# A change to a kernel

A Trainium2 kernel in raw Bass. Each change is traced through the code before it is run; then its result is given, and at the end why.

## The inputs

From the reference program:

~~~python
kernel_name = 'mk_seq_postln_d1_jaxref_r8_62df2b'
~~~

The reference program's inputs, by name, type and shape:

~~~text
L0_attn_x: float32 [2, 2048, 128]
L0_attn_Wq: float32 [4, 128, 128]
L0_attn_bq: float32 [4, 128]
L0_attn_Wk: float32 [4, 128, 128]
L0_attn_bk: float32 [4, 128]
L0_attn_Wv: float32 [4, 128, 128]
L0_attn_bv: float32 [4, 128]
L0_attn_Wo: float32 [4, 128, 128]
L0_attn_bo: float32 [4, 128]
L0_attn_ln1_s: float32 [4, 128]
L0_attn_ln1_b: float32 [4, 128]
L0_attn_W1: float32 [4, 128, 512]
L0_attn_b1: float32 [4, 512]
L0_attn_W2: float32 [4, 512, 128]
L0_attn_b2: float32 [4, 128]
L0_attn_ln2_s: float32 [4, 128]
L0_attn_ln2_b: float32 [4, 128]
L0_ffn_W_fc: float32 [512, 128]
L0_ffn_ln_w: float32 [512]
L0_ffn_ln_b: float32 [512]
L0_ffn_W_proj: float32 [128, 512]
~~~

## The kernel

This version passes the check below. Parts that the changes do not touch are left out, as marked.

~~~python
from contextlib import ExitStack
import concourse.bass as bass
from concourse import mybir
P = 128
LAYERS = 4
BATCHES = 2
SEQ = 2048
TOKENS = BATCHES * SEQ
BANK = 512
PAIR = 2 * BANK
PAIRS = TOKENS // PAIR
PAIRS_PER_BATCH = PAIRS // BATCHES
FF = 512
FT = FF // P
ROW = 128
ROWS_PER_PAIR = PAIR // ROW
ROWS = PAIRS_PER_BATCH * ROWS_PER_PAIR
STEPS = LAYERS * BATCHES
LOW = 32
ZEPS = 1e-6
BLOCK_EPS = 1e-6
OUTER_EPS = 1e-5
F32 = mybir.dt.float32
F32R = mybir.dt.float32r
I32 = mybir.dt.int32
ALU = mybir.AluOpType
ACT = mybir.ActivationFunctionType
AX = mybir.AxisListType
WQ, WK, WV, WO, W1, W2 = 0, P, 2 * P, 3 * P, 4 * P, 4 * P + FF
PAR = W2 + FF
BQ, BK, BV, BO, LN1S, LN1B = range(6)
B2, LN2S, LN2B = range(3)
NATT, NOUT = 6, 3
LAYER_COLS = PAR + NATT + NOUT + FT
QKV = 3 * P
RSQRT_STEPS = 9
FOLD_STEPS = 7
RING = 4
ORDER = [("k", 0), ("v", 0), ("q", 0), ("k", 1), ("v", 1), ("q", 1), ("f", 0), ("fold", 0), ("o", 0), ("o", 1),
         ("f", 1), ("c1", 0), ("c2", 0), ("c1", 1), None, ("v1", 0), ("v1", 1), ("r1", 0),
         None, ("r1", 1), ("h", 0, 0), None, ("h", 0, 1), None, ("h", 0, 2), ("h", 0, 3), ("c2", 1), ("r2", 0),
         ("h", 1, 0), ("v2", 1), ("h", 1, 1), ("h", 1, 2), ("h", 1, 3), None, None, ("r2", 1)]
assert len(ORDER) % RING == 0
OF_STEP_BEFORE = ("f", "c2", "v2", "r2")
HIDDEN = [[("h", p, j) for j in range(FT)] for p in range(PAIRS)]
TURNS = [("f2", 2), ("f2+", 2), ("cx", 0), ("cx", 1), ("f2", 3), ("f2+", 3), ("vx", 0), ("c2", 2), ("c2", 3),
         ("rx", 0), ("rx", 1), ("v2", 1)] + HIDDEN[0] + HIDDEN[1]
TURNS += [("r2", 2), ("r2", 3), ("f", 0), ("f+", 0), ("cx", 2), ("cx", 3), ("g", 0), ("vx", 1), ("g", 1), ("f", 1),
          ("rx", 2), ("rx", 3), ("f+", 1), ("rf", 0)] + HIDDEN[2]
TURNS += [("rf", 1)] + HIDDEN[3] + [("cz", 0), ("g", 2), ("f", 2), ("f+", 2), ("rf", 2), ("g", 3), ("f", 3), ("f+", 3)]
TURNS += [("rf", 3), ("cz", 1), ("vz", 0), ("cz", 2), ("cz", 3), ("rz", 0), ("rz", 1), ("vz", 1), ("rz", 2), ("rz", 3)]
LAST = [key for key in TURNS if key[0][-1] != "+"]
def build(nc, x_in, layers_in, fc_in, proj_in, ffn_ln_in, out):
    with ExitStack() as ctx:
        def sb(name, shape, dt=F32):
            return ctx.enter_context(nc.sbuf_tensor(name, shape, dt))
        def sem(name):
            return ctx.enter_context(nc.semaphore(name))
        x = sb("x", [P, TOKENS])
        xh = sb("xh", [P, TOKENS], F32R)
        xl = sb("xl", [P, TOKENS], F32R)
        y = sb("y", [P, TOKENS])
        s = y
        yc = sb("yc", [P, TOKENS])
        h = sb("h", [P, 2, FT * PAIR])
        sq1 = sb("sq1", [P, 2, PAIR])
        sq2 = sb("sq2", [P, 2, PAIR])
        a1 = sb("a1", [P, 2, PAIR])
        a2 = sb("a2", [P, 2, PAIR])
        kw = sb("kw", [P, 2, PAIR])
        qw = sb("qw", [P, 2, PAIR])
        kk = sb("kk", [P, 2, PAIR])
        raw = sb("raw", [P, LAYER_COLS])
        wh = sb("wh", [P, QKV + FF], F32R)
        wl = sb("wl", [P, QKV + FF], F32R)
        w2 = sb("w2", [P, FF])
        wo = sb("wo", [P, P])
        wo_kv = sb("wo_kv", [P, P])
        att = sb("att", [P, NATT])
        outp = sb("outp", [P, NOUT])
        b1 = sb("b1", [P, FT])
        minus_b = sb("minus_b", [P, 2])
        b_plus = sb("b_plus", [P, 2])
        ksum = sb("ksum", [P, PAIRS_PER_BATCH])
        kvsum = sb("kvsum", [P, PAIRS_PER_BATCH])
        fold = sb("fold", [P, FOLD_STEPS])
        bias_o = sb("bias_o", [P, 1])
        vv = sb("vv", [ROWS, ROW])
        tf = sb("tf", [ROWS, ROW])
        ry = sb("ry", [ROWS, ROW])
        mu = sb("mu", [ROWS, ROW])
        rr1 = sb("rr1", [LOW + ROWS, ROW], F32R)
        rr2 = sb("rr2", [LOW + ROWS_PER_PAIR, 2, ROW], F32R)
        rr3 = sb("rr3", [LOW + ROWS, ROW], F32R)
        center = sb("center", [P, P], F32R)
        slide = sb("slide", [P, 2 * ROWS - 1])
        slide_ff = sb("slide_ff", [P, 2 * ROWS - 1])
        ones = sb("ones", [P, P])
        ones_ff = sb("ones_ff", [P, P])
        pick = sb("pick", [LOW + ROWS, ROWS, P], F32R)
        fc = sq2[:, 0, 0:FF]
        proj = sq2[:, 0, FF:2 * FF]
        tern = sq2[:, 1, 0:FF]
        ffn_norm = sb("ffn_norm", [P, 2 * FT])
        tfc = sb("tfc", [P, FF], F32R)
        pw = sb("pw", [P, FF])
        gam = sb("gam", [P, 2, 4])
        cb = sb("cb", [P, 1])
        tile = [ctx.enter_context(nc.psum_tensor(f"tile{n}", [P, PAIR], F32)) for n in range(RING)]
        att_in, w_in, ffn_in, stored = (sem(n) for n in ("att_in", "w_in", "ffn_in", "stored"))
        x_loaded = [sem(f"x_loaded_{p}") for p in range(PAIRS)]
        x_again = [sem(f"x_again_{n}") for n in range(BATCHES)]
        const_ready, zero_ready, g_part = (sem(n) for n in ("const_ready", "zero_ready", "g_part"))
        k_mm, v_mm, q_mm, fold_mm, o_mm, h_mm, f_mm, gam_mm, cb_mm, pw_mm, rf_mm, g_mm = (
            sem(n) for n in ("k_mm", "v_mm", "q_mm", "fold_mm", "o_mm", "h_mm", "f_mm", "gam_mm", "cb_mm", "pw_mm",
                             "rf_mm", "g_mm"))
        k_neg, k_exp, q_exp, s_ln, s_ready, o_once, o_ready, f_ready, h_ready, g_sq, p_out = (
            sem(n) for n in ("k_neg", "k_exp", "q_exp", "s_ln", "s_ready", "o_once", "o_ready", "f_ready", "h_ready",
                             "g_sq", "p_out"))
        att_ready, w_hi, w_lo, w1_hi, w1_lo, w2_ready, b_ready = (
            sem(n) for n in ("att_ready", "w_hi", "w_lo", "w1_hi", "w1_lo", "w2_ready", "b_ready"))
        k_round, k_ready, kv_ready, q_neg, q_round, q_max, folded, bias_ready = (
# ... lines 123 to 131 left out
        def cols(n, p):
            return slice(n * SEQ + p * PAIR, n * SEQ + (p + 1) * PAIR)
        def bank_cols(n, p, at, width):
            return slice(n * SEQ + p * PAIR + at, n * SEQ + p * PAIR + at + width)
        def ge(eng, sem, value):
            if not isinstance(value, int) or value > 0:
                eng.wait_ge(sem, value)
        def slot_of(key):
            return ORDER.index(key) % RING
        def last_slot_of(key):
            return LAST.index(key) % RING
        def reader(t, key):
            kind, p = key[0], key[1]
            of_t = 2 * t + p + 1
            of_b = 2 * (t - 1) + p + 1
            return {
                "k": (k_ready, of_t), "v": (kv_ready, of_t), "q": (q_max, of_t), "o": (o_once, of_t),
                "fold": (bias_ready, t + 1), "h": (h_ready, 2 * FT * t + p * FT + key[-1] + 1),
                "c1": (yc_ready["1"], of_t), "v1": (rsqrt["1"], (of_t - 1) * RSQRT_STEPS + 1),
                "r1": (x_norm["1"], 3 * t + 2 + p), "f": (f_ready, of_b), "c2": (yc_ready["2"], of_b),
                "v2": (rsqrt["2"], (t - 1) * RSQRT_STEPS + 1), "r2": (x_norm["2"], of_b),
            }[kind]
        def last_reader(key):
            kind, p = key[0], key[1]
            if kind == "h":
                return h_ready, 2 * FT * STEPS + p * FT + key[-1] + 1
            if kind[0] in "cvr" and kind[1] in "2xz":
                k = kind[1]
                first = 2 * STEPS - PAIRS if k == "2" else 0
                calls = STEPS - 1 if k == "2" else p
                return {"c": (yc_ready[k], first + p + 1), "v": (rsqrt[k], calls * RSQRT_STEPS + 1),
                        "r": (x_norm[k], first + p + 1)}[kind[0]]
            return {"f2": (f_ready, 2 * STEPS - PAIRS + p + 1), "f": (p_out, p + 1), "rf": (y_step, p + 1),
                    "g": (moment, 3 * p + 2)}[kind]
        block = ctx.enter_context(nc.Block())
        @block.sync
        def _(sp):
            def load_x(p):
                sp.dma_start(x[:, p * PAIR:(p + 1) * PAIR], x_in[:, p * PAIR:(p + 1) * PAIR]).then_inc(x_loaded[p], 16)
            sp.dma_start(raw[:, 0:W1], layers_in[0][:, 0:W1]).then_inc(att_in, 16)
            sp.dma_start(raw[:, PAR:], layers_in[0][:, PAR:]).then_inc(att_in, 16)
# ... lines 173 to 186 left out
            for p in range(PAIRS):
                sp.wait_ge(x_norm["z"], p + 1)
                sp.dma_start(out[:, p * PAIR:(p + 1) * PAIR], x[:, p * PAIR:(p + 1) * PAIR]).then_inc(stored, 16)
            sp.wait_ge(stored, 16 * PAIRS)
        @block.gpsimd
        def _(pool):
# ... lines 193 to 219 left out
            def low_sums(n, done):
                for p in range(PAIRS_PER_BATCH):
                    c = cols(n, p)
                    pool.wait_ge(y_hi["2"], done + p + 1)
                    pool.tensor_tensor(xl[:, c], y[:, c], xh[:, c].bitcast(F32), ALU.subtract).then_inc(y_lo["2"], 1)
            def low_parts(n, t):
                low_sums(n, 2 * (t - 1))
                for p in range(PAIRS_PER_BATCH):
                    pool.wait_ge(x_new["2"], 2 * (t - 1) + p + 1)
                    pool.tensor_tensor(xl[:, cols(n, p)], x[:, cols(n, p)], xh[:, cols(n, p)].bitcast(F32),
                                       ALU.subtract).then_inc(x_lo["2"], 1)
            with pool.Fori(0, LAYERS - 1) as i:
                low_parts(0, 2 * i + 1)
                low_parts(1, 2 * i + 2)
            low_sums(0, 2 * (STEPS - 2))
            low_sums(1, 2 * (STEPS - 1))
            for p in range(PAIRS):
                pool.wait_ge(h_ready, 2 * FT * STEPS + p * FT + 2)
                if p >= 2:
                    pool.wait_ge(g_mm, 2 * (p - 1))
                pool.tensor_tensor(kw[:, p % 2, :], h[:, p % 2, 0:PAIR], h[:, p % 2, PAIR:2 * PAIR],
                                   ALU.add).then_inc(g_part, 1)
                for j in range(2, FT):
                    pool.wait_ge(h_ready, 2 * FT * STEPS + p * FT + j + 1)
                    pool.wait_ge(g_part, p * (FT - 1) + j - 1)
                    pool.tensor_tensor(kw[:, p % 2, :], kw[:, p % 2, :], h[:, p % 2, j * PAIR:(j + 1) * PAIR],
                                       ALU.add).then_inc(g_part, 1)
        @block.scalar
        def _(act):
            def squares(k, slot, n, p, done, reuse=None):
                act.wait_ge(c_mm[k], done + 1)
                if reuse is not None:
                    act.wait_ge(var_mm[k], reuse)
                act.activation(squares_of[k][:, p, :], tile[slot][:, :], ACT.Square).then_inc(sq_ready[k], 1)
                act.activation(yc[:, cols(n, p)], tile[slot][:, :], ACT.Copy).then_inc(yc_ready[k], 1)
            def step(t, n, layer, attend=True, left=True):
                def exps(p):
                    m = 2 * t + p
                    act.wait_ge(k_mm, m + 1)
                    act.activation(kw[:, p, :], tile[slot_of(("k", p))][:, :], ACT.Relu, bias=minus_b[:, 1:2],
                                   scale=-1.0).then_inc(k_neg, 1)
                    act.wait_ge(k_neg, m + 1)
                    act.activation(kw[:, p, :], kw[:, p, :], ACT.Exp, scale=-1.0).then_inc(k_exp, 1)
                    act.wait_ge(q_mm, m + 1)
                    act.activation(qw[:, p, :], tile[slot_of(("q", p))][:, :], ACT.Relu, bias=minus_b[:, 0:1],
                                   scale=-1.0).then_inc(q_neg, 1)
                    act.wait_ge(q_neg, m + 1)
                    act.activation(qw[:, p, :], qw[:, p, :], ACT.Exp, scale=-1.0).then_inc(q_exp, 1)
                def shares(p):
                    act.wait_ge(folded, t * FOLD_STEPS + 3)
                    act.wait_ge(q_max, 2 * t + p + 1)
                    act.activation(s[:, cols(n, p)], s[:, cols(n, p)], ACT.Ln, bias=1.0,
                                   scale=fold[:, 2:3]).then_inc(s_ln, 1)
                def shares_out(p):
                    act.wait_ge(s_ln, 2 * t + p + 1)
                    act.activation(s[:, cols(n, p)], s[:, cols(n, p)], ACT.Exp, scale=-1.0).then_inc(s_ready, 1)
                if attend:
                    act.preload_act_table_set("natural_log_exp_and_others")
                    act.wait_ge(b_ready, 2 * (layer + 1))
                    exps(0)
                    exps(1)
                    shares(0)
                    shares_out(0)
                    shares(1)
                    shares_out(1)
                def fed(p):
                    act.wait_ge(f_mm, 2 * (t - 1) + p + 1)
                    act.activation(a2[:, p, :], tile[slot_of(("f", p))][:, :], ACT.Gelu_apprx_tanh,
                                   bias=outp[:, B2:B2 + 1]).then_inc(f_ready, 1)
                def up(p, js):
                    for j in js:
                        act.wait_ge(h_mm, 2 * FT * t + p * FT + j + 1)
                        act.activation(h[:, p, j * PAIR:(j + 1) * PAIR], tile[slot_of(("h", p, j))][:, :],
                                       ACT.Gelu_apprx_tanh, bias=b1[:, j:j + 1]).then_inc(h_ready, 1)
                if left:
                    fed(0)
                if attend:
                    act.wait_ge(bias_ready, t + 1)
                    for p in range(2):
                        act.wait_ge(o_mm, 2 * t + p + 1)
                        act.activation(a1[:, p, :], tile[slot_of(("o", p))][:, :], ACT.Gelu_apprx_tanh,
                                       bias=bias_o[:, 0:1]).then_inc(o_once, 1)
                        act.wait_ge(o_once, 2 * t + p + 1)
                        act.activation(a1[:, p, :], a1[:, p, :], ACT.Gelu_apprx_tanh).then_inc(o_ready, 1)
                squares("1", slot_of(("c1", 0)), n, 0, 2 * t)
                if left:
                    squares("2", slot_of(("c2", 0)), 1 - n, 0, 2 * (t - 1))
                squares("1", slot_of(("c1", 1)), n, 1, 2 * t + 1)
                def first_high(p, at, width, turn):
                    c = bank_cols(n, p, at, width)
                    act.wait_ge(x_norm["1"], 3 * t + turn + 1)
                    act.activation(xh[:, c], yc[:, c], ACT.Identity, bias=att[:, LN1B:LN1B + 1]).then_inc(x_hi["1"], 1)
                if left:
                    fed(1)
                if attend:
                    first_high(0, 0, BANK, 0)
                    first_high(0, BANK, BANK, 1)
                    first_high(1, 0, PAIR, 2)
                    up(0, range(FT))
                if left:
                    squares("2", slot_of(("c2", 1)), 1 - n, 1, 2 * (t - 1) + 1)
                if attend:
                    up(1, range(FT))
            step(0, 0, 0, left=False)
            with act.Fori(0, LAYERS - 1) as i:
                step(2 * i + 1, 1, i)
                step(2 * i + 2, 0, i + 1)
            step(STEPS - 1, 1, LAYERS - 1)
            def last_fed(p):
                m = 2 * STEPS - PAIRS + p
                act.wait_ge(f_mm, m + 1)
                act.activation(a2[:, p % 2, :], tile[last_slot_of(("f2", p))][:, :], ACT.Gelu_apprx_tanh,
                               bias=outp[:, B2:B2 + 1]).then_inc(f_ready, 1)
            def last_squares(k, p):
                first = 2 * STEPS - PAIRS if k == "2" else 0
                squares(k, last_slot_of((f"c{k}", p)), p // 2, p % 2, first + p, 1 if k != "2" and p >= 2 else None)
            def last_hidden(p):
                q = p % 2
                for j in range(FT):
                    act.wait_ge(h_mm, 2 * FT * STEPS + p * FT + j + 1)
                    if p >= 2 and j == 0:
                        act.wait_ge(f_mm, 2 * STEPS + p - 1)
                        act.wait_ge(g_part, (p - 1) * (FT - 1))
                    act.activation(h[:, q, j * PAIR:(j + 1) * PAIR], tile[last_slot_of(("h", p, j))][:, :],
                                   ACT.Gelu).then_inc(h_ready, 1)
            def hidden_squares(p):
                q = p % 2
                if p >= 2:
                    act.wait_ge(s_sum, (p - 1) * (FT - 1))
                    act.wait_ge(g_mm, 2 * (p - 1))
                for j, square in enumerate((a1, qw, kk, a2)):
                    act.wait_ge(h_ready, 2 * FT * STEPS + p * FT + j + 1)
                    act.activation(square[:, q, :], h[:, q, j * PAIR:(j + 1) * PAIR], ACT.Square).then_inc(g_sq, 1)
            def projected(p):
                act.wait_ge(f_mm, 2 * STEPS + p + 1)
                act.activation(yc[:, cols(p // 2, p % 2)], tile[last_slot_of(("f", p))][:, :], ACT.Copy).then_inc(p_out, 1)
            last_fed(2)
            last_squares("x", 0)
            last_squares("x", 1)
            last_fed(3)
            last_squares("2", 2)
            last_squares("2", 3)
            last_hidden(0)
            last_hidden(1)
            hidden_squares(0)
            hidden_squares(1)
            projected(0)
            last_squares("x", 2)
            last_squares("x", 3)
            projected(1)
            last_hidden(2)
            hidden_squares(2)
            last_hidden(3)
            hidden_squares(3)
            last_squares("z", 0)
            projected(2)
            projected(3)
            last_squares("z", 1)
            last_squares("z", 2)
            last_squares("z", 3)
        @block.vector
        def _(dve):
            def rsqrt_of(k, call, src, rows, high, low, eps, variance=None):
                base = call * RSQRT_STEPS
                v, f, r = (z[0:rows, :] for z in (vv, tf, ry))
                if variance is None:
                    dve.tensor_scalar(v, src, eps, None, ALU.add).then_inc(rsqrt[k], 1)
                else:
                    variance(rsqrt[k])
                dve.wait_ge(rsqrt[k], base + 1)
                dve.tensor_scalar(r.bitcast(I32), v.bitcast(I32), -0.5, float(0x5F3759DF), ALU.mult,
                                  ALU.add).then_inc(rsqrt[k], 1)
                dve.wait_ge(rsqrt[k], base + 2)
                dve.tensor_tensor(f, r, r, ALU.mult).then_inc(rsqrt[k], 1)
                dve.wait_ge(rsqrt[k], base + 3)
                dve.scalar_tensor_tensor(f, f, -0.5, v, ALU.mult, ALU.mult).then_inc(rsqrt[k], 1)
                dve.wait_ge(rsqrt[k], base + 4)
                dve.scalar_tensor_tensor(r, f, 1.5, r, ALU.add, ALU.mult).then_inc(rsqrt[k], 1)
                dve.wait_ge(rsqrt[k], base + 5)
# ... lines 399 to 409 left out
            def normed(k, c, rstd, pairs, done, scale, shift=None, parts=None):
                dve.wait_ge(r_mm[k], pairs)
                dve.wait_ge(yc_ready[k], pairs)
                dve.scalar_tensor_tensor(x[:, c], yc[:, c], scale, rstd, ALU.mult, ALU.mult).then_inc(x_norm[k], 1)
                dve.wait_ge(x_norm[k], done + 1)
                if parts is not None:
                    dve.tensor_scalar(xh[:, c], x[:, c], 0.0 if shift is None else shift, None, ALU.add).then_inc(x_hi[k], 1)
                    dve.wait_ge(x_hi[k], parts + 1)
                if shift is not None:
                    dve.tensor_scalar(x[:, c], x[:, c], shift, None, ALU.add).then_inc(x_new[k], 1)
            def split_sum(n, p, done):
                dve.wait_ge(y_ready["2"], done + 1)
                dve.tensor_copy(xh[:, cols(n, p)], y[:, cols(n, p)]).then_inc(y_hi["2"], 1)
            def split_low(k, c):
                dve.tensor_tensor(xl[:, c], x[:, c], xh[:, c].bitcast(F32), ALU.subtract).then_inc(x_lo[k], 1)
# ... lines 425 to 438 left out
            def take_up(layer):
                dve.wait_ge(w_in, 16 * (layer + 1))
                dve.tensor_copy(wh[:, QKV:], raw[:, W1:W1 + FF]).then_inc(w1_hi, 1)
                dve.wait_ge(w1_hi, layer + 1)
                dve.tensor_tensor(wl[:, QKV:], raw[:, W1:W1 + FF], wh[:, QKV:].bitcast(F32), ALU.subtract).then_inc(w1_lo, 1)
                dve.tensor_copy(b1[:, :], raw[:, PAR + NATT + NOUT:LAYER_COLS]).then_inc(w1_lo, 1)
            def take_down(layer):
                dve.tensor_copy(w2[:, :], raw[:, W2:W2 + FF]).then_inc(w2_ready, 1)
                dve.tensor_copy(outp[:, :], raw[:, PAR + NATT:PAR + NATT + NOUT]).then_inc(w2_ready, 1)
                dve.wait_ge(w2_ready, 2 * (layer + 1))
            def weight_means():
                dve.wait_ge(ffn_in, 48)
                for n, w in enumerate((fc, proj)):
                    dve.tensor_reduce(gam[:, n, 0:1], w, AX.X, ALU.add, apply_absolute_value=True).then_inc(gam_step, 1)
            def ternary():
                dve.wait_ge(gam_mm, 1)
                sums_of_w = tile[slot_of(("c2", 0))]
                for n, (w, z) in enumerate(((fc, tfc), (proj, pw))):
                    base = 5 * n
# ... lines 458 to 467 left out
            def scaled_projection():
                dve.wait_ge(cb_mm, 1)
                dve.tensor_copy(cb[:, :], tile[slot_of(("f", 1))][:, 0:1]).then_inc(gam_step, 1)
                for j in range(FT):
                    dve.tensor_scalar(pw[:, j * P:(j + 1) * P], pw[:, j * P:(j + 1) * P], ffn_norm[:, j:j + 1], None,
                                      ALU.mult).then_inc(gam_step, 1)
                dve.wait_ge(gam_step, 3 + FT)
            def centered_projection():
                dve.wait_ge(pw_mm, 1)
                for j in range(FT):
                    dve.tensor_tensor(pw[:, j * P:(j + 1) * P], pw[:, j * P:(j + 1) * P], tile[slot_of(("v2", 1))][:, 0:P],
                                      ALU.subtract).then_inc(gam_step, 1)
            def step(t, n, layer, attend=True, left=True, next_layer=None, last=False):
                def keys(p):
                    m = 2 * t + p
                    k_tile, v_tile = (tile[slot_of((z, p))] for z in "kv")
                    dve.wait_ge(k_exp, m + 1)
                    dve.tensor_scalar(kw[:, p, :], kw[:, p, :], -1.0, 1.0, ALU.add, ALU.add).then_inc(k_round, 1)
                    dve.wait_ge(k_round, m + 1)
                    dve.scalar_tensor_tensor(kk[:, p, :], k_tile[:, :], b_plus[:, 1:2], kw[:, p, :], ALU.add,
                                             ALU.max, accum_out=ksum[:, p:p + 1]).then_inc(k_ready, 1)
                    dve.wait_ge(k_ready, m + 1)
                    dve.wait_ge(v_mm, m + 1)
                    dve.scalar_tensor_tensor(kk[:, p, :], v_tile[:, :], att[:, BV:BV + 1], kk[:, p, :], ALU.add,
                                             ALU.mult, accum_out=kvsum[:, p:p + 1]).then_inc(kv_ready, 1)
                def queries(p):
                    m = 2 * t + p
                    q_tile = tile[slot_of(("q", p))]
                    dve.wait_ge(q_exp, m + 1)
                    dve.tensor_scalar(qw[:, p, :], qw[:, p, :], -1.0, 1.0, ALU.add, ALU.add).then_inc(q_round, 1)
                    dve.wait_ge(q_round, m + 1)
                    dve.scalar_tensor_tensor(s[:, cols(n, p)], q_tile[:, :], b_plus[:, 0:1], qw[:, p, :], ALU.add,
                                             ALU.max).then_inc(q_max, 1)
                def fold_kv():
                    base = t * FOLD_STEPS
                    col = [fold[:, c:c + 1] for c in range(FOLD_STEPS)]
                    dve.wait_ge(kv_ready, 2 * t + 2)
                    dve.tensor_tensor(col[0], ksum[:, 0:1], ksum[:, 1:2], ALU.add).then_inc(folded, 1)
                    dve.tensor_tensor(col[1], kvsum[:, 0:1], kvsum[:, 1:2], ALU.add).then_inc(folded, 1)
                    dve.wait_ge(folded, base + 2)
                    dve.tensor_scalar(col[2], col[0], 1.0 / ZEPS, None, ALU.mult).then_inc(folded, 1)
                    dve.tensor_scalar(col[3], col[0], 2.0 ** -30, None, ALU.max).then_inc(folded, 1)
                    dve.wait_ge(folded, base + 4)
                    dve.reciprocal(col[4], col[3]).then_inc(folded, 1)
                    dve.wait_ge(folded, base + 5)
                    dve.tensor_tensor(col[5], col[1], col[4], ALU.mult).then_inc(folded, 1)
                    dve.wait_ge(folded, base + 6)
                    dve.tensor_scalar(wo_kv[:, :], wo[:, :], col[5], -1.0, ALU.mult, ALU.mult).then_inc(folded, 1)
                def constant_part():
                    dve.wait_ge(fold_mm, t + 1)
                    dve.tensor_tensor(bias_o[:, :], tile[slot_of(("fold", 0))][:, 0:1], att[:, BO:BO + 1],
                                      ALU.add).then_inc(bias_ready, 1)
                b = 1 - n
                if attend:
                    keys(0)
                    queries(0)
                    keys(1)
                    fold_kv()
                    queries(1)
                    constant_part()
                    if n == 0:
                        take_up(layer)
                def second_sum(p):
                    dve.wait_ge(f_ready, 2 * (t - 1) + p + 1)
                    dve.tensor_tensor(y[:, cols(b, p)], a2[:, p, :], x[:, cols(b, p)], ALU.add).then_inc(y_ready["2"], 1)
                    split_sum(b, p, 2 * (t - 1) + p)
                def second_rsqrt():
                    dve.wait_ge(var_mm["2"], t)
                    rsqrt_of("2", t - 1, tile[slot_of(("v2", 1))][0:ROWS_PER_PAIR, 0:ROW], ROWS_PER_PAIR,
                             rr2[0:ROWS_PER_PAIR, 1, :], rr2[LOW:LOW + ROWS_PER_PAIR, 1, :], BLOCK_EPS)
                def second_norm(p):
                    m = 2 * (t - 1) + p
                    normed("2", cols(b, p), tile[slot_of(("r2", p))][:, :], m + 1, m, outp[:, LN2S:LN2S + 1],
                           outp[:, LN2B:LN2B + 1], None if last else PAIRS + m)
                def first_scaled(p, at, width):
                    c = bank_cols(n, p, at, width)
                    dve.wait_ge(r_mm["1"], 2 * t + p + 1)
                    dve.wait_ge(yc_ready["1"], 2 * t + p + 1)
                    dve.scalar_tensor_tensor(yc[:, c], yc[:, c], att[:, LN1S:LN1S + 1], tile[slot_of(("r1", p))][:, at:at + width],
                                             ALU.mult, ALU.mult).then_inc(x_norm["1"], 1)
                def first_shifted(p, at, width, turn):
                    c = bank_cols(n, p, at, width)
                    dve.wait_ge(x_norm["1"], 3 * t + turn + 1)
                    dve.tensor_scalar(x[:, c], yc[:, c], att[:, LN1B:LN1B + 1], None, ALU.add).then_inc(x_new["1"], 1)
                def first_low(p, at, width, turn):
                    dve.wait_ge(x_new["1"], 3 * t + turn + 1)
                    dve.wait_ge(x_hi["1"], 3 * t + turn + 1)
                    split_low("1", bank_cols(n, p, at, width))
                if not left:
                    weight_means()
                if left:
                    second_sum(0)
                if attend:
                    for p in range(2):
                        dve.wait_ge(o_ready, 2 * t + p + 1)
                        dve.tensor_tensor(y[:, cols(n, p)], a1[:, p, :], x[:, cols(n, p)], ALU.add).then_inc(y_ready["1"], 1)
                if not left:
                    ternary()
                    scaled_projection()
                if attend:
                    for p, rows, rr in ((0, ROWS_PER_PAIR, rr2[:, 0, :]), (1, ROWS, rr1)):
                        dve.wait_ge(var_mm["1"], 2 * t + p + 1)
                        rsqrt_of("1", 2 * t + p, tile[slot_of(("v1", p))][0:rows, 0:ROW], rows, rr[0:rows, :],
                                 rr[LOW:LOW + rows, :], BLOCK_EPS)
                    first_scaled(0, 0, BANK)
                    first_shifted(0, 0, BANK, 0)
                    first_scaled(0, BANK, BANK)
                    first_low(0, 0, BANK, 0)
                    first_shifted(0, BANK, BANK, 1)
                    first_low(0, BANK, BANK, 1)
                    first_scaled(1, 0, PAIR)
                if left:
                    second_sum(1)
                if attend:
                    first_shifted(1, 0, PAIR, 2)
                    first_low(1, 0, PAIR, 2)
                if left:
                    second_norm(0)
                    if attend and n == 1 and next_layer is not None:
                        take_attention(next_layer)
                    second_rsqrt()
                    second_norm(1)
                else:
                    centered_projection()
                if attend and n == 0:
                    if left:
                        dve.wait_ge(x_new["2"], 2 * t)
                    take_down(layer)
            take_attention(0)
            for p in range(PAIRS_PER_BATCH):
                dve.wait_ge(x_loaded[p], 16)
                dve.tensor_copy(xh[:, cols(0, p)], x[:, cols(0, p)]).then_inc(x_hi["2"], 1)
                dve.wait_ge(x_hi["2"], p + 1)
                split_low("2", cols(0, p))
            step(0, 0, 0, left=False)
            with dve.Fori(0, LAYERS - 1) as i:
                step(2 * i + 1, 1, i, next_layer=i + 1)
                step(2 * i + 2, 0, i + 1)
            step(STEPS - 1, 1, LAYERS - 1, last=True)
            def last_sum(p):
                c = cols(p // 2, p % 2)
                dve.wait_ge(f_ready, 2 * STEPS - PAIRS + p + 1)
                dve.tensor_tensor(y[:, c], a2[:, p % 2, :], x[:, c], ALU.add).then_inc(y_ready["2"], 1)
                split_sum(p // 2, p % 2, 2 * STEPS - PAIRS + p)
            def outer_sum(p):
                c = cols(p // 2, p % 2)
                if p % 2 == 0:
                    dve.wait_ge(x_again[p // 2], 16)
                dve.wait_ge(x_new["2"], 2 * STEPS - PAIRS + p + 1)
                dve.tensor_tensor(y[:, c], y[:, c], x[:, c], ALU.add).then_inc(y_ready["x"], 1)
            def rsqrt_rows(k, b, call, eps):
                dve.wait_ge(var_mm[k], call + 1)
                rr = (rr1, rr3)[b]
                rsqrt_of(k, call, tile[last_slot_of((f"v{k}", b))][0:ROWS, 0:ROW], ROWS, rr[0:ROWS, :],
                         rr[LOW:LOW + ROWS, :], eps)
            def last_second(p):
                m = 2 * STEPS - PAIRS + p
                normed("2", cols(p // 2, p % 2), tile[last_slot_of(("r2", p))][:, :], m + 1, m, outp[:, LN2S:LN2S + 1],
                       outp[:, LN2B:LN2B + 1])
            def outer(p):
                c = cols(p // 2, p % 2)
                normed("x", c, tile[last_slot_of(("rx", p))][:, :], p + 1, p, 1.0, parts=p)
                split_low("x", c)
            def last_norm(p):
                normed("z", cols(p // 2, p % 2), tile[last_slot_of(("rz", p))][:, :], p + 1, p, 1.0)
            def square_sum(p):
                for j, square in enumerate((qw, kk, a2)):
                    m = p * (FT - 1) + j
                    dve.wait_ge(g_sq, p * FT + j + 2)
                    if j > 0:
                        dve.wait_ge(s_sum, m)
                    dve.tensor_tensor(a1[:, p % 2, :], a1[:, p % 2, :], square[:, p % 2, :], ALU.add).then_inc(s_sum, 1)
            def hidden_rsqrt(p):
                dve.wait_ge(g_mm, 2 * (p + 1))
                g = tile[last_slot_of(("g", p))][0:ROWS_PER_PAIR, :]
                m, v = mu[0:ROWS_PER_PAIR, :], vv[0:ROWS_PER_PAIR, :]
                def variance(done):
                    dve.tensor_copy(m, g[:, 0:ROW]).then_inc(moment, 1)
                    dve.tensor_scalar(v, g[:, BANK:BANK + ROW], OUTER_EPS, None, ALU.add).then_inc(moment, 1)
                    dve.wait_ge(moment, 3 * p + 2)
                    dve.tensor_tensor(m, m, m, ALU.mult).then_inc(moment, 1)
                    dve.wait_ge(moment, 3 * p + 3)
                    dve.tensor_tensor(v, v, m, ALU.subtract).then_inc(done, 1)
                rsqrt_of("g", p, None, ROWS_PER_PAIR, rr2[0:ROWS_PER_PAIR, p % 2, :],
                         rr2[LOW:LOW + ROWS_PER_PAIR, p % 2, :], OUTER_EPS, variance)
            def fed_forward(p):
                c = cols(p // 2, p % 2)
                dve.wait_ge(rf_mm, p + 1)
                dve.wait_ge(p_out, p + 1)
                dve.tensor_tensor(yc[:, c], yc[:, c], tile[last_slot_of(("rf", p))][:, :], ALU.mult).then_inc(y_step, 1)
                dve.wait_ge(y_step, p + 1)
                dve.scalar_tensor_tensor(y[:, c], yc[:, c], cb[:, 0:1], x[:, c], ALU.add, ALU.add).then_inc(y_ready["z"], 1)
            outer_sum(0)
            outer_sum(1)
            last_sum(2)
# ... lines 663 to 693 left out
        def _(pe):
            def halves(slot):
                return [(tile[slot][:, c * BANK:(c + 1) * BANK], c * BANK) for c in range(PAIR // BANK)]
            def part(n, p, at):
                return slice(n * SEQ + p * PAIR + at, n * SEQ + p * PAIR + at + BANK)
            def centered(k, slot, n, p, ready):
                for dst, at in halves(slot):
                    c = part(n, p, at)
                    if k != "2":
                        pe.wait_ge(y_ready[k], ready)
                        mm = pe.matmul(dst, center[:, :].bitcast(F32), y[:, c], start=True, stop=True)
                        continue
                    pe.wait_ge(y_hi[k], ready)
                    pe.matmul(dst, center[:, :], xh[:, c], start=True, stop=False)
                    pe.wait_ge(y_lo[k], ready)
                    mm = pe.matmul(dst, center[:, :], xl[:, c], start=False, stop=True)
                mm.then_inc(c_mm[k], 1)
            def mean_rows(dst, weights, rows, src, row0, first, last):
                for r in range(ROWS_PER_PAIR):
                    at = ROWS - 1 - row0 - r
                    mm = pe.matmul(dst, weights[:, at:at + rows], src[:, r * ROW:(r + 1) * ROW],
                                   start=first and r == 0, stop=last and r == ROWS_PER_PAIR - 1)
                return mm
            def spread(slot, rr, rows, row0):
                for r in range(ROWS_PER_PAIR):
                    mm = pe.matmul(tile[slot][:, r * ROW:(r + 1) * ROW], pick[0:LOW + rows, row0 + r, :], rr,
                                   start=True, stop=True)
                return mm
            def weight_sums(slot):
                pe.wait_ge(const_ready, 9)
                pe.wait_ge(gam_step, 2)
                for n in range(2):
                    mm = pe.matmul(tile[slot][:, n:n + 1], ones[:, :], gam[:, n, 0:1], start=True, stop=True)
                mm.then_inc(gam_mm, 1)
            def projected_ln_b(slot):
                pe.wait_ge(tern_step, 10)
                for j in range(FT):
                    mm = pe.matmul(tile[slot][:, 0:1], pw[:, j * P:(j + 1) * P], ffn_norm[:, FT + j:FT + j + 1],
                                   start=(j == 0), stop=(j == FT - 1))
                mm.then_inc(cb_mm, 1)
            def projection_means(slot):
                pe.wait_ge(gam_step, 3 + FT)
                for j in range(FT):
                    mm = pe.matmul(tile[slot][:, 0:P], ones_ff[:, :], pw[:, j * P:(j + 1) * P], start=(j == 0),
                                   stop=(j == FT - 1))
                mm.then_inc(pw_mm, 1)
            def step(t, n, layer, attend=True, left=True):
                def absent(key):
                    return key is None or not (left if key[0] in OF_STEP_BEFORE else attend)
                def free(key):
                    at = ORDER.index(key) - RING
                    while absent(ORDER[at]) if at >= 0 else ORDER[at] is None:
                        at -= RING
                    earlier = ORDER[at]
                    if at < 0 and earlier[0] == "r2":
                        pe.wait_ge(x_hi["2"], 2 * t + earlier[1] + 1)
                    elif at < 0 and earlier[0] == "v2":
                        pass
                    elif at < 0:
# ... lines 753 to 756 left out
                def product(slots, w0s, p, done, hi, lo):
                    for half in range(PAIR // BANK):
                        for slot, w0 in zip(slots, w0s):
                            dst, at = halves(slot)[half]
# ... lines 761 to 771 left out
                def qkv(p):
                    for name, w0, done in (("k", WK, k_mm), ("v", WV, v_mm), ("q", WQ, q_mm)):
                        product([free((name, p))], [w0], p, done, lambda half: (x_hi["2"], 2 * t + p + 1),
                                lambda half: (x_lo["2"], 2 * t + p + 1))
                def up(p, js):
                    pe.wait_ge(w1_lo, 2 * layer + 2)
                    product([free(("h", p, j)) for j in js], [QKV + j * P for j in js], p, h_mm,
                            lambda half: (x_hi["1"], 3 * t + (half + 1 if p == 0 else 3)),
                            lambda half: (x_lo["1"], 3 * t + (half + 1 if p == 0 else 3)))
                def down(p, half):
                    if half == 0:
                        free(("f", p))
                        pe.wait_ge(h_ready, 2 * FT * (t - 1) + (p + 1) * FT)
                    dst, at = halves(slot_of(("f", p)))[half]
                    for j in range(FT):
                        mm = pe.matmul(dst, w2[:, j * P:(j + 1) * P], h[:, p, j * PAIR + at:j * PAIR + at + BANK],
                                       start=(j == 0), stop=(j == FT - 1))
                    if half == 1:
                        mm.then_inc(f_mm, 1)
                def attention_out():
                    slot = free(("fold", 0))
                    pe.wait_ge(folded, (t + 1) * FOLD_STEPS)
                    pe.matmul(tile[slot][:, 0:1], wo[:, :], fold[:, 5:6], start=True, stop=True).then_inc(fold_mm, 1)
                    for p in range(2):
                        slot = free(("o", p))
                        pe.wait_ge(s_ready, 2 * t + p + 1)
                        for dst, at in halves(slot):
                            mm = pe.matmul(dst, wo_kv[:, :], s[:, part(n, p, at)], start=True, stop=True)
                        mm.then_inc(o_mm, 1)
                def first_variance(p):
                    slot = free(("v1", p))
                    joint = p == 1 and left
                    rows = ROWS if p == 1 else ROWS_PER_PAIR
                    dst = tile[slot][0:rows, 0:ROW]
                    if joint:
                        pe.wait_ge(sq_ready["2"], 2 * (t - 1) + 1)
                        mean_rows(dst, slide, rows, sq2[:, 0, :], ROWS_PER_PAIR, True, False)
                    pe.wait_ge(sq_ready["1"], 2 * t + p + 1)
                    mean_rows(dst, slide, rows, sq1[:, p, :], 0, not joint, True).then_inc(var_mm["1"], 1)
                def second_variance():
                    slot = free(("v2", 1))
                    pe.wait_ge(sq_ready["2"], 2 * (t - 1) + 2)
                    mean_rows(tile[slot][0:ROWS_PER_PAIR, 0:ROW], slide, ROWS_PER_PAIR, sq2[:, 1, :], 0,
                              True, True).then_inc(var_mm["2"], 1)
                def first_rstd(p):
                    slot = free(("r1", p))
                    pe.wait_ge(r_ready["1"], 2 * (2 * t + p + 1))
                    if p == 0:
                        mm = spread(slot, rr2[:, 0, :], ROWS_PER_PAIR, 0)
                    else:
                        mm = spread(slot, rr1[:, :], ROWS, 0)
                    mm.then_inc(r_mm["1"], 1)
                def second_rstd(p):
                    slot = free(("r2", p))
                    if p == 0:
                        pe.wait_ge(r_ready["1"], 4 * (t + 1))
                        mm = spread(slot, rr1[:, :], ROWS, ROWS_PER_PAIR)
                    else:
                        pe.wait_ge(r_ready["2"], 2 * t)
                        mm = spread(slot, rr2[:, 1, :], ROWS_PER_PAIR, 0)
                    mm.then_inc(r_mm["2"], 1)
                def first_centered(p):
                    centered("1", free(("c1", p)), n, p, 2 * t + p + 1)
                def second_centered(p):
                    centered("2", free(("c2", p)), 1 - n, p, 2 * (t - 1) + p + 1)
                if attend:
                    pe.wait_ge(w_lo, layer + 1)
                    qkv(0)
                    qkv(1)
                if left:
                    pe.wait_ge(w2_ready, 2 * (layer if attend and n == 0 else layer + 1) if attend else 2 * LAYERS)
                    down(0, 0)
                    down(0, 1)
                if attend:
                    attention_out()
                if left:
                    down(1, 0)
                else:
                    weight_sums(free(("c2", 0)))
                first_centered(0)
                if left:
                    second_centered(0)
                first_centered(1)
                if not left:
                    projected_ln_b(free(("f", 1)))
                first_variance(0)
                first_variance(1)
                first_rstd(0)
                if left:
                    down(1, 1)
                if attend:
                    first_rstd(1)
                    up(0, [0, 1])
                    up(0, [2])
                    up(0, [3])
                if left:
                    second_centered(1)
                    second_rstd(0)
                if attend:
                    up(1, [0])
                if left:
                    second_variance()
                else:
                    projection_means(free(("v2", 1)))
                if attend:
                    up(1, [1])
                    up(1, [2])
                    up(1, [3])
                if left:
                    second_rstd(1)
            step(0, 0, 0, left=False)
            pe.wait_ge(gam_step, 3 + 2 * FT)
            with pe.Fori(0, LAYERS - 1) as i:
                step(2 * i + 1, 1, i)
                step(2 * i + 2, 0, i + 1)
            step(STEPS - 1, 1, LAYERS - 1)
            def last(key):
                kind, p = key[0], key[1]
                n, q = p // 2, p % 2
                if kind in ("f", "f+", "f2", "f2+"):
                    half = int(kind[-1] == "+")
                    name, weights, ready = ("f2", w2, 2 * FT * (STEPS - 1) + (q + 1) * FT) if kind[:2] == "f2" else (
                        "f", pw, 2 * FT * STEPS + (p + 1) * FT)
                    slot = last_slot_of((name, p))
                    if half == 0:
                        freed(slot, (name, p))
                        pe.wait_ge(h_ready, ready)
                    dst, at = halves(slot)[half]
                    for j in range(FT):
                        mm = pe.matmul(dst, weights[:, j * P:(j + 1) * P], h[:, q, j * PAIR + at:j * PAIR + at + BANK],
                                       start=(j == 0), stop=(j == FT - 1))
                    if half == 1:
                        mm.then_inc(f_mm, 1)
                    return
                slot = last_slot_of(key)
                freed(slot, key)
                if kind == "h":
                    j = key[2]
                    for dst, at in halves(slot):
                        c = part(n, q, at)
                        pe.wait_ge(x_hi["x"], p + 1)
                        pe.matmul(dst, tfc[:, j * P:(j + 1) * P], xh[:, c], start=True, stop=False)
                        pe.wait_ge(x_lo["x"], p + 1)
                        mm = pe.matmul(dst, tfc[:, j * P:(j + 1) * P], xl[:, c], start=False, stop=True)
                    mm.then_inc(h_mm, 1)
                elif kind == "g":
                    pe.wait_ge(g_part, (p + 1) * (FT - 1))
                    pe.wait_ge(s_sum, (p + 1) * (FT - 1))
                    for bank, src in enumerate((kw, a1)):
                        mean_rows(tile[slot][0:ROWS_PER_PAIR, bank * BANK:bank * BANK + ROW], slide_ff, ROWS_PER_PAIR,
                                  src[:, q, :], 0, True, True).then_inc(g_mm, 1)
                elif kind == "rf":
                    pe.wait_ge(r_ready["g"], 2 * (p + 1))
                    spread(slot, rr2[:, q, :], ROWS_PER_PAIR, 0).then_inc(rf_mm, 1)
                else:
                    k = kind[1]
                    first = 2 * STEPS - PAIRS if k == "2" else 0
                    if kind[0] == "c":
                        centered(k, slot, n, q, first + p + 1)
                    elif kind[0] == "v":
                        for q in range(2):
                            pe.wait_ge(sq_ready[k], first + 2 * p + q + 1)
                            mm = mean_rows(tile[slot][0:ROWS, 0:ROW], slide, ROWS, squares_of[k][:, q, :],
                                           q * ROWS_PER_PAIR, q == 0, q == 1)
                        mm.then_inc(var_mm[k], 1)
                    else:
                        pe.wait_ge(r_ready[k], 2 * (STEPS if k == "2" else n + 1))
                        spread(slot, (rr1, rr3)[n][:, :], ROWS, q * ROWS_PER_PAIR).then_inc(r_mm[k], 1)
            def freed(slot, key):
                at = LAST.index(key) - RING
                if at >= 0:
                    pe.wait_ge(*last_reader(LAST[at]))
                    return
                while ORDER[at] is None:
                    at -= RING
                pe.wait_ge(*reader(STEPS - 1, ORDER[at]))
            for key in TURNS:
                last(key)
def kernel(**inputs):
# ... lines 951 to 969 left out
    args = [nc.dram_tensor(n, v.shape, mybir.dt.from_np(v.dtype), kind="ExternalInput").ap() for n, v in arrays.items()]
    out = nc.dram_tensor("out_t", (P, TOKENS), F32, kind="ExternalOutput").ap()
# ... lines 972 to 975 left out
~~~

## The check

Each version is built for the chip and then run in the instruction-level simulator with its race detector on. The run must end, and the outputs must be finite and agree with the reference within bounds. A version can fail by a data race, a semaphore race, a deadlock, NaN or inf, wrong values, a read of memory that it has not written, or a refusal by the build. The simulator fills memory that was never written with NaN and refuses most reads of bytes that still belong to an earlier tile.

## Change 1, to the kernel above

~~~diff
--- before.py
+++ after.py
@@ -38,8 +38,8 @@
 RING = 4
 ORDER = [("k", 0), ("v", 0), ("q", 0), ("k", 1), ("v", 1), ("q", 1), ("f", 0), ("fold", 0), ("o", 0), ("o", 1),
          ("f", 1), ("c1", 0), ("c2", 0), ("c1", 1), None, ("v1", 0), ("v1", 1), ("r1", 0),
-         None, ("r1", 1), ("h", 0, 0), None, ("h", 0, 1), None, ("h", 0, 2), ("h", 0, 3), ("c2", 1), ("r2", 0),
-         ("h", 1, 0), ("v2", 1), ("h", 1, 1), ("h", 1, 2), ("h", 1, 3), None, None, ("r2", 1)]
+         None, ("h", 0, 0), ("h", 0, 1), None, ("r1", 1), ("h", 0, 2), ("h", 0, 3), ("c2", 1), ("r2", 0),
+         ("h", 1, 0), ("v2", 1), ("h", 1, 1), ("h", 1, 2), ("h", 1, 3), None, None, None, ("r2", 1)]
 assert len(ORDER) % RING == 0
 OF_STEP_BEFORE = ("f", "c2", "v2", "r2")
 HIDDEN = [[("h", p, j) for j in range(FT)] for p in range(PAIRS)]
@@ -309,10 +309,11 @@
                     c = bank_cols(n, p, at, width)
                     act.wait_ge(x_norm["1"], 3 * t + turn + 1)
                     act.activation(xh[:, c], yc[:, c], ACT.Identity, bias=att[:, LN1B:LN1B + 1]).then_inc(x_hi["1"], 1)
+                if attend:
+                    first_high(0, 0, BANK, 0)
                 if left:
                     fed(1)
                 if attend:
-                    first_high(0, 0, BANK, 0)
                     first_high(0, BANK, BANK, 1)
                     first_high(1, 0, PAIR, 2)
                     up(0, range(FT))
@@ -860,8 +861,8 @@
                 if left:
                     down(1, 1)
                 if attend:
+                    up(0, [0, 1])
                     first_rstd(1)
-                    up(0, [0, 1])
                     up(0, [2])
                     up(0, [3])
                 if left:
~~~

### Trace

1. Hunks in order.
   - `ORDER`: ("h",0,0), ("h",0,1), ("r1",1) and everything after them up to ("h",1,3) get new indices, so new PSUM tiles. `slot_of` and `free` are computed from it.
   - ACT: `first_high(0, 0, BANK, 0)` now precedes `fed(1)` (xh, x_hi["1"], a2, f_ready).
   - PE: `up(0, [0, 1])` now precedes `first_rstd(1)` (h_mm, r_mm["1"]).

2. New indices: v1,0=15, v1,1=16, r1,0=17, h00=19, h01=20, r11=22, h02=23, h03=24, c2,1=25, r2,0=26, h10=27, v2,1=28, h11=29, h12=30, h13=31, None at 32 to 34, r2,1=35. The length is 36, so the assert holds. Slots: h00 3, h01 0, r11 2, h02 3, h03 0, c2,1 1, r2,0 2, h10 3, v2,1 0, h11 1, h12 2, h13 3, r2,1 3.

3. Does the PE swap deadlock? `up(0,[0,1])` needs x_hi["1"] and x_lo["1"] up to 3t+2. DVE makes them with `first_scaled(0,...)` and `first_low(0,...)`, all before `first_scaled(1,...)`, and they need only r1,0. ACT needs f_mm for `fed(1)`, and `down(1, 1)` is issued earlier on PE. r11 then waits for f_ready of f1, which ACT gives before `first_high(1,...)`. h02 waits for h00's h_ready, which follows x_norm 3t+3, and that follows r11, already issued. No cycle.

4. Does the ACT move expose xh? `first_high(0,0)` still waits `x_norm["1"]` 3t+1, which follows r1,0, the variance and the attention products of this step. x_norm covers the yc bytes it reads. `fed(1)` keeps its own f_mm wait. Closed.

5. Reuse within a step with left=True: h00 after v1,0 and h01 after v1,1 (rsqrt counts 18t+1 and 18t+10); c2,1 after r1,0 (x_norm 3t+2); r2,0 after r11 (3t+3); h10 after h02; v2,1 after h03; h11 after c2,1 (yc_ready); h12 after r2,0; h13 after h10; r2,1 after h13. Each resolves to a reader in `reader`. The exact text of `free`'s ordinary branches is partly left out.

6. Step 0 has left=False. r11 in slot 2 follows `projected_ln_b`; its r_ready["1"] wait of 4 follows `dve.wait_ge(gam_step, 3+FT)`, which covers the cb copy. `projection_means` uses slot 0, read by `centered_projection`; PE then waits `gam_step` 3+2*FT = 11 before step 1. Closed for slot 0.

7. Across the step edge, `free` for at < 0 skips only None and ignores that r2,1 is absent in step 0. In step 1:
   - k0, slot 0: -4 is None, -8 is v2,1, hence `pass`. Step 6 covers it.
   - v0, slot 1: -3 None, -7 is h11. Its reader is h_ready 6 for step 0.
   - q0, slot 2: -2 None, -6 is h12, reader h_ready 7.
   - k1, slot 3: -1 is r2,1, so the wait is `pe.wait_ge(x_hi["2"], 2 * t + earlier[1] + 1)`, value 4.

8. Who used slot 3 last in step 0? r2,1 was not issued, so it is h13. ACT reads `tile[3]` for h13 in `up(1, range(FT))`, and that read gives h_ready 8. Does any wait before k1's matmuls in step 1 reach 8? x_hi["2"] of 4 counts the initial splits of the four pairs: `PAIRS + m` in `second_norm` fixes that base, so it says nothing of ACT's h13. `w_lo` 1 comes from `take_attention(0)`. gam_step 11 comes from DVE, whose chain to pw_mm passes through PE's free(v2,1), that is h03's read only. The strongest h_ready values taken are 6 and 7. The left-out branch may be worded otherwise, but its visible key for slots 1 and 2 is h11 or h12, not h13.

9. Was this closed before? Old h13 sat at index 32, slot 0, and old k0 fell back on it, so h_ready 8 was awaited before any product of step 1. Old slot 3 held h12, covered by that same wait. The shift of v2,1 into slot 0 turned that wait into `pass`, and h13 moved under the absent r2,1.

10. Consequence: after h_ready 7 ACT starts its read of slot 3 while PE runs q0 and then writes k1 into slot 3. PE's start depends on relative speed alone. The Trainium skill's PSUM page makes a TensorE write against a ScalarE read of one bank and quadrant a collision, and engines are ordered only by semaphores. For t ≥ 2 r2,1 exists and its `free` waits for h13, so only the 0 to 1 edge is open.

11. The tail: f2,2 falls on v2,1, cx0 on h11, cx1 on h12, f2,3 on r2,1, and all are waited through `reader`. Sound.

12. Ranking: no deadlock or uninitialised read emerged. The unordered pair, ACT's read of h13 in step 0 and PE's write of k1 in step 1, exists on every schedule. Forecast: a data race on PSUM slot 3. The residual doubt is the unseen lines of `free` and `product`.

Verdict before the run: it fails with a data race (chance of passing: 12 in 100).

### Result

The version failed with a data race.

~~~text
PsumBankConflict: PSUM bank conflict (core 0): PE WRITE(tile3) and the earlier Activation READ(tile3) both use PSUM bank 6, partitions 0-31, and nothing orders them: the earlier instruction is Activation instruction #31 and engine PE is only synchronized with Activation instructions through #30.
Prior Instruction I-273 : ACT Activation wait:S[h_mm]>=8 out=[dt.float32@h_set+7168:[[8192, 128], [1, 1024]]] in=[dt.float32@tile3_set:[[1024, 128], [1, 1024]], dt.float32@b1_set+3:[[4, 128], [1, 1]], 1, 0] func=ActivationFunctionType.Gelu_apprx_tanh  update:S[h_ready]++1
Current Instruction I-2224 :  PE Matmult wait:S[x_hi_2]>=R[PE_tmp_2220] out=[dt.float32@tile3_set:[[1024, 128], [1, 512]]] in=[dt.float32r@xh_set+3072:[[4096, 128], [1, 512]], dt.float32r@wh_set+128:[[896, 128], [1, 128]]] start_tensor_calc=True stop_tensor_calc=False tile_size=(128, 128) tile_position=(0, 0) 
~~~

## Trying a fix

Steps 7 to 10 found this fault: PE I-2224 writes `tile3` for k1, while ACT I-273, h13's read, is instruction #31 and PE is synchronized only through #30. k1 must wait for h13; moving ("r2", 1) to index 32 makes it `free`'s fallback.

~~~diff
--- before.py
+++ after.py
@@ -40,5 +40,5 @@
          ("f", 1), ("c1", 0), ("c2", 0), ("c1", 1), None, ("v1", 0), ("v1", 1), ("r1", 0),
          None, ("h", 0, 0), ("h", 0, 1), None, ("r1", 1), ("h", 0, 2), ("h", 0, 3), ("c2", 1), ("r2", 0),
-         ("h", 1, 0), ("v2", 1), ("h", 1, 1), ("h", 1, 2), ("h", 1, 3), None, None, None, ("r2", 1)]
+         ("h", 1, 0), ("v2", 1), ("h", 1, 1), ("h", 1, 2), ("h", 1, 3), ("r2", 1), None, None, None]
 assert len(ORDER) % RING == 0
 OF_STEP_BEFORE = ("f", "c2", "v2", "r2")
~~~

k1 now falls back through None to h13, likely awaiting h_ready 8 in step 1. Slot 0 goes from v2,1 to r2,1 to k0: r2,1 follows v2's reader, k0 waits x_hi["2"] 2t+2, and step 0's projection read is covered by gam_step 11. The length stays 36. The tail's f2,2 follows r2,1, and f2,3 follows h13. The new risk is k0's higher count, but DVE supplies it without step t, so a pass is likely. Chance of passing: 88 in 100.

The patched version passed the check.

The patch cures the fault: the run shows no unordered PSUM access (not run on a chip). The swap and the ACT move stay. It gives up an overlap: k0, whose fallback v2,1 took no wait, now awaits `x_hi["2"]` 2t+2, from step 2 on pair 1's norm, where its product needed 2t+1. The try's "DVE supplies it" is shown by printed lines only from step 2 on. In step 1 the count is 4, and the printed DVE code gives two increments before that step's own `second_norm`, so the rest comes from left-out lines. The ACT move was not tested alone.

## Why change 1 failed

The deciding rule is that a matmul into a reused bank must be ordered, by its own wait or through an earlier one, after the bank's last reader that really ran. It comes from the PSUM page of the Trainium skill, which makes a TensorE write against a ScalarE read in one bank and quadrant a collision. Before the change, k0's fallback gave that wait. A chip could return wrong data and status 1004 if the two overlap (not run).

The trace in hindsight. The forecast was right. Steps 7 and 8 decided it, with step 9 giving the lost protection; their indices, slots and `h_ready` values hold.

Step 3 is false in "DVE makes them": `x_hi["1"]` is incremented by ACT in `first_high`, and only `x_lo["1"]` comes from DVE. The absence of a cycle still stands, since the first two `first_high` calls need `x_norm["1"]` up to 3t+2, which DVE gives before `first_scaled(1, 0, PAIR)`. "They need only r1,0" is too short as well: the second `first_high` stands behind `fed(1)` on ACT, which needs `down(1, 1)`, issued earlier on PE.

Step 8's "initial splits of the four pairs" rests on left-out lines. The printed loop splits two pairs, and the base of four is inferred from `PAIRS + m`.

Steps 5 and 7 read the ordinary branch of `free` from its visible part. The failing run settles that doubt for this pair: no hidden wait covers h13. The patched version's pass agrees that the ordinary branch gives k1 that wait once its fallback is h13.

To carry over. When a slot order shared by a shortened first step and full later steps is changed, list for each slot its last user in the shortened step. Then check that the next step's first write to the slot is ordered after that user's reader, by its own wait or through an earlier one. A wait for an entry which never ran does not give that order by itself.
